# A change to a kernel

A Trainium2 kernel in raw Bass. Each change is traced through the code before it is run; then its result is given, and at the end why.

## The inputs

From the reference program:

~~~python
kernel_name = 'mk_decoder_preln_d1_seqx_r8_495d3c'
~~~

The reference program's inputs, by name, type and shape:

~~~text
x: float32 [4, 256, 256]
ctx_512: float32 [4, 256, 64]
L0_attn_Wqkv: float32 [768, 256]
L0_attn_Wout: float32 [256, 256]
L0_xattn_Wq: float32 [64, 64]
L0_xattn_Wk: float32 [64, 64]
L0_xattn_gamma_raw: float32 []
L0_ffn_gate_w: float32 [256, 64]
L0_ffn_bias: float32 [64]
L0_ffn_w_gate: float32 [64, 256, 96]
L0_ffn_w_up: float32 [64, 256, 96]
L0_ffn_w_down: float32 [64, 96, 256]
L0_ffn_ws_gate: float32 [256, 96]
L0_ffn_ws_up: float32 [256, 96]
L0_ffn_ws_down: float32 [96, 256]
~~~

## The kernel

This version passes the check below. Parts that the changes do not touch are left out, as marked.

~~~python
from contextlib import ExitStack
import numpy as np
import concourse.bass as bass
from concourse import mybir
F32 = mybir.dt.float32
BF16 = mybir.dt.bfloat16
I32 = mybir.dt.int32
ALU = mybir.AluOpType
ACT = mybir.ActivationFunctionType
AX = mybir.AxisListType.X
P = 128
B, S, E = 4, 256, 256
T = B * S
NT = T // P
TPB = S // P
H, D = 16, 16
# ... lines 17 to 19 left out
NE, KE, FF = 64, 6, 96
NG, KG = 8, 4
CAP = 2 * (2 * 128 * KE // NE)
CP = 64
# ... lines 24 to 30 left out
RA = 8
RP = 22
# ... lines 33 to 45 left out
EPS = 1e-5
NEG = -1e30
TERMS_Q = (0, 0, 0, 1, 1, 2)
TERMS_K = (0, 1, 2, 0, 1, 0)
KT = len(TERMS_Q) * D
HPC = P // D
STEPS = [(step[:-1] if step[0] not in "FGZ" else step[0], int(step[-1] if step[0] not in "FGZ" else step[1:])) for step in """
# ... lines 53 to 62 stand in the diff
AREAS = {"gen": [], "proj": [], "unit": [], "out": []}
# ... lines 64 to 73 stand in the diff
        AREAS["out"] += [(0, _b - 1), (1, _b - 1)]
    if _st[0] == "U":
        _n = int(_st[1])
        AREAS["unit"] += [(T_UNITS[_n], _b - 1)] * (_b >= 1) + [(S_UNITS[_n], _b)] * (_b < B)
# ... lines 78 to 83 stand in the diff
    slot_dram = nc.dram_tensor("slot_rows", [SLOTS, ROW], F32, kind="Internal").ap()
    z_dram = nc.dram_tensor("expert_rows", [T * 8, E], F32, kind="Internal").ap()
    with ExitStack() as ctx:
# ... lines 87 to 90 left out
        def sem(name):
            return ctx.enter_context(nc.semaphore(name))
        res = sb("res", [P, NT, E])
        rows = sb("rows", [P, NT, ROW])
        x3 = rows[:, :, 0:E]
        meta = rows[:, :, E:ROW].rearrange("p t (e v) -> p t e v", v=2)
        x3T = sb("x3T", [P, 2, T])
        adj = sb("adj", [P, NT, S])
        ring = sb("ring", [P, RA, 2, 2, 2, FF])
        ring_dn = sb("ring_dn", [P, RA, 2, E])
        identf = sb("identf", [P, P])
        identb = sb("identb", [P, P], BF16)
        tri = sb("tri", [P, P], BF16)
        ones = sb("ones", [P, P], BF16)
        gatew = sb("gatew", [P, 2, NE])
        wsgu = sb("wsgu", [P, 2, 2 * FF])
        wsdn = sb("wsdn", [FF, E])
        biasb = sb("biasb", [P, NE])
# ... lines 109 to 113 left out
        keep = sb("keep", [P, 4, NE])
        mv = sb("mv", [P, 3, TPB, 2])
        st6 = sb("st6", [P, TPB, 6])
        rstd = sb("rstd", [P, 3, TPB])
        srs = sb("srs", [P, TPB])
        gam = sb("gam", [P, 4])
        blank = sb("blank", [P, ROW])
        zero = blank[:, 0:E]
        cexp = sb("cexp", [P, 2])
        shift = sb("shift", [P, 3, TPB])
        grow = sb("grow", [P, TPB])
# ... lines 125 to 128 left out
        def cut(phase, *shape, dt=F32):
            n = int(np.prod(shape))
            words = n if dt != BF16 else (n + 1) // 2
            a = arena[:, at[phase]:at[phase] + words]
            at[phase] += words
            if dt != F32:
                a = a.bitcast(dt)
            names = "abcde"[:len(shape)]
            if len(shape) > 1:
                a = a.rearrange(f"p ({' '.join(names)}) -> p {' '.join(names)}",
                                **{k: v for k, v in zip(names[1:], shape[1:])})
            return a
        AT = "attention"
# ... lines 142 to 153 left out
        wo = cut(AT, 2, E)
        masks, masksT = cut(AT, P, dt=BF16), cut(AT, P, dt=BF16)
        sel = cut(AT, H, dt=BF16)
        late = ring[:, RA - 6:].rearrange("p r e c g f -> p (r e c g f)")[:, 0:H * S].bitcast(BF16).rearrange("p (a h s) -> p a h s", a=2, h=H)
# ... lines 158 to 167 left out
        onT = cut(AT, 2, S)
        rec = cut(AT, TPB, H)
        mix = otok
# ... lines 171 to 175 left out
        MO = "moe"
        score = cut(MO, NT, NE)
        sbias = cut(MO, NT, NE)
        hi1, lo1 = cut(MO, NT * NG, 4), cut(MO, NT * NG, 4)
        hi2, lo2, ta2, tb2 = (cut(MO, NT * NG, 2) for _ in range(4))
        hi3, lo3, ta3, tb3 = (cut(MO, NT * NG, 1) for _ in range(4))
        gsum = cut(MO, NT, 12)
# ... lines 183 to 189 stand in the diff
        eout = cut(MO, NT, NE + 2)
        selb = cut(MO, 2 * NT - 1, NE, dt=BF16)
        wsel = cut(MO, NT, NE)
        wsum = cut(MO, NT)
        kept = cut(MO, NT, NE)
        goal = cut(MO, NT, NE)
        rank = cut(MO, NT, NE)
# ... lines 197 to 217 left out
        unit = pb("unit", [P, 2, 1024])
        proj = pb("proj", [P, 1024])
        gen = pb("gen", [P, 512])
        outp = pb("outp", [P, 512])
# ... lines 222 to 236 left out
        full = {a: sem(f"{a}_full") for a in AREAS}
        free = {"gen": sem("gen_free"), "proj": sem("proj_free"), "out": sem("out_free"),
                "unit": [sem("unit_free0"), sem("unit_free1")]}
        ident_ready, pads_ready, const_ready, order_ready, pick_ready, moe_pads = (
            sem(n) for n in ("ident_ready", "pads_ready", "const_ready", "order_ready", "pick_ready", "moe_pads"))
# ... lines 242 to 247 stand in the diff
        x3_ready = sem("x3_ready")
        sel_ready, place_ready = sem("sel_ready"), sem("place_ready")
        sh_act = sem("sh_act")
        index_ready = sem("index_ready")
# ... lines 252 to 256 left out
        def filled(eng, area, name):
            eng.wait_ge(full[area], nth(area, name) + 1)
        def emptied(eng, area, name):
            n = nth(area, name)
            if area == "unit":
                eng.wait_ge(free["unit"][n % 2], n // 2 + 1)
            else:
                eng.wait_ge(free[area], n + 1)
        def unit_free(name):
            return free["unit"][nth("unit", name) % 2]
        def unit_at(name):
            return unit[:, nth("unit", name) % 2, :]
        def gate_up_weights(p):
            s = p % RP
            if s < RA:
                return ring[:, s].rearrange("p e c g f -> p e c (g f)")
            return ring2[:, s - RA, 0:8 * FF].rearrange("p (e c n) -> p e c n", e=2, c=2)
# ... lines 274 to 279 stand in the diff
            src = slot_dram[(2 * g + e) * PPG * CAP:(2 * g + e + 1) * PPG * CAP].rearrange("(s q) w -> s (q w)", q=PPG)
            eng.dma_start(xg[CP * e:CP * e + CAP, g % NX].rearrange("p q w -> p (q w)"), src).then_inc(slots_in[g % NX], 16)
        block = ctx.enter_context(nc.Block())
        @block.sync
        def _(sp):
# ... lines 285 to 299 left out
            def ring_fill(p):
                sp.dma_start(gate_up_weights(p).rearrange("p e c n -> p (e c n)"), w_gu[p]).then_inc(ring_in[p % RP], 16)
                sp.dma_start(down_weights(p)[0:FF].rearrange("p e n -> p (e n)"), w_dn[p]).then_inc(ring_in[p % RP], 16)
            def stack(b, j):
                sp.wait_ge((part0, part1, part2)[j], b + 1)
                for a, dst, terms in ((0, qst, TERMS_Q), (1, kst, TERMS_K)):
                    src = parts[b % 2][:, j, 2 * a:2 * a + 2, :].rearrange("p c s -> p (c s)")
                    for n, term in enumerate(terms):
# ... lines 308 to 314 stand in the diff
                        filled(sp, "unit", (T_UNITS[-1], b - 3))
                    for j in range(3):
                        stack(b, j)
                    if b == B - 1:
                        sp.wait_ge(zero_ready, 1)
                        sp.dma_start(slot_dram.rearrange("(a p) w -> p a w", p=P), blank[:, :].unsqueeze(1).broadcast_to((P, SLOTS // P, ROW))).then_inc(blank_out, 16)
# ... lines 321 to 333 stand in the diff
                slot_half(sp, g, 0)
            for p in range(NP - RP):
                sp.wait_ge(y_full, HOME[p] + 1)
# ... lines 337 to 354 left out
        def _(pe):
            mm = nc.tensor.matmul
            def claim(area, name):
                n = nth(area, name)
                if area == "unit":
                    if n >= 2:
                        pe.wait_ge(free["unit"][n % 2], n // 2)
                elif n >= 1:
                    pe.wait_ge(free[area], n)
# ... lines 364 to 465 left out
            def last_outputs(b):
# ... lines 467 to 478 stand in the diff
                for t in range(TPB):
                    for hg in range(4):
                        last = nc.tensor.transpose(proj[:, (4 * t + hg) * P:(4 * t + hg + 1) * P], oT[:, hg, t * P:(t + 1) * P], identf[:, :])
                last.then_inc(full["proj"], 1)
            def heads_by_dim(b):
                claim("gen", ("onT", b))
                emptied(pe, "proj", ("otok", b))
                for c in range(2):
                    for t in range(TPB):
# ... lines 488 to 516 stand in the diff
                for g in range(2):
# ... lines 518 to 520 left out
            def shared_out(n):
                area, to = (("unit", unit_at(("sd", 0))), ("proj", proj))[n]
                claim(area, ("sd", n))
                emptied(pe, "unit", ("sg", n))
                for j in range(4):
                    t = 4 * n + j
# ... lines 527 to 541 stand in the diff
            def tokens_in(n):
# ... lines 543 to 623 left out
        def _(sc):
            steps = [0]
            act_fn = nc.scalar.activation
            def link(ins):
                steps[0] += 1
                ins.then_inc(act_step, 1)
                sc.wait_ge(act_step, steps[0])
# ... lines 631 to 642 left out
            def gates(u):
                if u == 0:
                    sc.wait_ge(gamma_in, 16)
                    act_fn(gam[:, 1:2], gam[:, 0:1], ACT.Sigmoid).then_inc(gamma_sig, 1)
                act_fn(adj[:, 4 * u:4 * u + 4, :].rearrange("p t s -> p (t s)"), unit_at(("sim", u)), ACT.Sigmoid,
# ... lines 648 to 654 stand in the diff
            def rows_of(b):
                return res[:, TPB * b:TPB * b + TPB, :]
            def norm1(b):
                if b >= 2:
                    filled(sc, "gen", ("xnT", b - 2))
                spread(xn[:, b % 2], rows_of(b), "ln1", b).then_inc(xn_ready, 1)
# ... lines 661 to 671 stand in the diff
                nc.scalar.copy(xnT[:, b % 2].rearrange("p c s -> p (c s)"), gen[:, :]).then_inc(free["gen"], 1)
            def values(b):
# ... lines 674 to 712 left out
            def output_dims(b):
# ... lines 714 to 732 stand in the diff
                    run[stage](b)
# ... lines 734 to 764 left out
        def _(gp):
            steps = [0]
            def link(ins):
                steps[0] += 1
                ins.then_inc(pool_step, 1)
                gp.wait_ge(pool_step, steps[0])
# ... lines 771 to 775 left out
            gp.wait_ge(ident_ready, 1)
# ... lines 777 to 782 stand in the diff
                pool.tensor_scalar(nmean[:, :], mv[:, k, :, 0], -1.0, None, ALU.mult)
                link(pool.tensor_scalar(srs[:, :], mv[:, k, :, 1], EPS, None, ALU.add))
                link(pool.tensor_tensor(rstd[:, k, :], srs[:, :], cexp[:, 0:1].broadcast_to((P, TPB)), ALU.pow))
                if kind == "ln2":
                    link(pool.tensor_scalar(rstd[:, k, :], rstd[:, k, :], gam[:, 2:3], None, ALU.mult))
                    link(pool.tensor_scalar(grow[:, :], rstd[:, k, :], 1.0, None, ALU.add))
                pool.tensor_tensor(shift[:, k, :], nmean[:, :], rstd[:, k, :], ALU.mult).then_inc(norm_ready, 1)
                gp.wait_ge(norm_ready, n + 1)
# ... lines 791 to 847 left out
            def routing_constants(_):
# ... lines 849 to 852 left out
                link(pool.memset(gpick, NEG))
# ... lines 854 to 859 stand in the diff
            def place_rows(n):
                if n and len(placements) == NT * KE:
                    gp.wait_ge(blank_out, 16)
                for _ in range(min(n, len(placements))):
                    done = NT * KE - len(placements)
                    t, k = placements.pop(0)
                    if done < TPB * KE and done % 2 == 0 and 0 <= done // 2 - 1 < len(T_UNITS) - 1:
                        filled(gp, "unit", (T_UNITS[done // 2 - 1], B - 1))
                    gp.wait_ge(place_ready, [t0 <= t < t1 for t0, t1 in GROUPS].index(True) + 1)
# ... lines 869 to 875 stand in the diff
                    constants()
# ... lines 877 to 884 stand in the diff
            place_rows(TPB * KE)
            def scatter(p):
                gp.wait_ge(y_free, p + 1)
# ... lines 888 to 894 stand in the diff
                scatter(p)
        @block.vector
        def _(ve):
            steps = [0]
            v = nc.vector
            def mark(ins):
                steps[0] += 1
                ins.then_inc(dve_step, 1)
                return steps[0]
            def need(n):
                ve.wait_ge(dve_step, n)
            def link(ins):
                need(mark(ins))
# ... lines 908 to 941 left out
            def stats(kind, b, src):
                k = int(kind[2]) - 1
                if NORMS.index((kind, b)):
                    ve.wait_ge(var_ready, NORMS.index((kind, b)))
                ends = [mark(v.bn_stats(st6[:, t, :], src[:, t, :])) for t in range(TPB)]
                if kind == "ln1" and b:
                    ve.wait_ge(xn_ready, b)
                if kind == "ln3" and b:
                    ve.wait_ge(x3_ready, b)
                for t in range(TPB):
                    need(ends[t])
                    ins = v.bn_aggr(mv[:, k, t, :], st6[:, t, :])
                ins.then_inc(var_ready, 1)
# ... lines 955 to 962 left out
            def rows_of(b):
                return res[:, TPB * b:TPB * b + TPB, :]
            def adj_of(b):
                return adj[:, TPB * b:TPB * b + TPB, :]
# ... lines 967 to 980 left out
                v.tensor_tensor(qkc, pv, cosb.unsqueeze(1).broadcast_to((P, 4, S)), ALU.mult).then_inc(free["proj"], 1)
# ... lines 982 to 1003 left out
                    v.tensor_copy(nmT, genb[:, 0:S]).then_inc(free["gen"], 1)
            def maxima(i):
                def step(b):
                    if b == B:
                        return
                    key = S_UNITS[i]
                    _, t, u = key
                    n = P * (t + 1)
                    c = 1024 // n
                    filled(ve, "unit", (key, b))
                    v.tensor_reduce(nmax[:, t, c * u:c * u + c], unit_at((key, b)).rearrange("p (h k) -> p h k", k=n), axis=AX,
                                    op=ALU.max, negate=True).then_inc(unit_free((key, b)), 1)
                return step
            def shift_parts(b):
# ... lines 1018 to 1023 left out
                link(v.tensor_copy(nmp[:, :, 0:H], nmax))
                link(v.tensor_tensor(nmr, nmax, nmp[:, :, 0:H], ALU.subtract))
# ... lines 1026 to 1033 stand in the diff
                link(v.reciprocal(rec, ov[:, :, :, D]))
                if b >= 1:
# ... lines 1036 to 1054 stand in the diff
                ts = slice(t0, t1)
                gs = slice(t0 * NG, t1 * NG)
                if n == 0:
# ... lines 1058 to 1090 stand in the diff
                    yield
                need(done)
                done = mark(v.tensor_copy(gpick[:, ts, 0:KG], gtop[:, ts, 0:KG]))
                yield
                need(done)
                for t in range(t0, t1):
# ... lines 1097 to 1109 stand in the diff
                    yield
                need(done)
                done = mark(v.tensor_copy(epick[:, ts, 0:KE], etop[:, ts, 0:KE]))
# ... lines 1113 to 1126 left out
                done = mark(v.reduce_sum(wsum[:, ts], wsel[:, ts], axis=AX))
                yield
                need(done)
                done = mark(v.reciprocal(wsum[:, ts], wsum[:, ts]))
                yield
# ... lines 1132 to 1139 stand in the diff
                yield
# ... lines 1141 to 1153 stand in the diff
                v.tensor_scalar(place[:, ts], top8[:, ts], -1.0, float(FAR), ALU.mult, ALU.add).then_inc(place_ready, 1)
                yield
# ... lines 1156 to 1170 left out
                v.tensor_tensor(r, r, of, ALU.add).then_inc(free["proj"] if n else unit_free(("sd", 0)), 1)
# ... lines 1172 to 1194 left out
            def one_hot(q):
                v.tensor_scalar(hot[:, q, :], count, slot_token[:, q:q + 1], None, ALU.is_equal).then_inc(hot_ready, 1)
# ... lines 1197 to 1203 stand in the diff
                if stage == "G":
                    route_some(b)
# ... lines 1206 to 1267 left out
    return np.repeat(cos, HPC, axis=0), np.repeat(sin, HPC, axis=0)
def kernel(x, ctx_512, L0_attn_Wqkv, L0_attn_Wout, L0_xattn_Wq, L0_xattn_Wk, L0_xattn_gamma_raw, L0_ffn_gate_w, L0_ffn_bias,
# ... lines 1270 to 1278 left out
    ins = {
        "x": a(x).reshape(T, E),
        "cosT": cos, "sinT": sin,
        "ctxT": a(ctx_512).reshape(T, DC).T,
        "wxT": _np.stack([a(L0_xattn_Wq).T, a(L0_xattn_Wk).T]),
        "wqkvT": _np.concatenate([w.reshape(HPC, 2, D, E).transpose(1, 2, 0, 3).reshape(E, E) for w in wqk] + [a(L0_attn_Wqkv)[2 * E:]]).T,
# ... lines 1285 to 1295 left out
    for name, arr in ins.items():
        arr = _np.ascontiguousarray(arr)
        arrays[f"in_{name}"] = arr
        args.append(nc.dram_tensor(f"in_{name}", arr.shape, _mybir.dt.from_np(arr.dtype), kind="ExternalInput").ap())
    args.append(nc.dram_tensor("out_0", (T, E), _mybir.dt.float32, kind="ExternalOutput").ap())
# ... lines 1301 to 1303 left out
~~~

## The check

Each version is built for the chip and then run in the instruction-level simulator with its race detector on. The run must end, and the outputs must be finite and agree with the reference within bounds. A version can fail by a data race, a semaphore race, a deadlock, NaN or inf, wrong values, a read of memory that it has not written, or a refusal by the build. The simulator fills memory that was never written with NaN and refuses most reads of bytes that still belong to an earlier tile.

## Change 1, to the kernel above

~~~diff
--- before.py
+++ after.py
@@ -53,10 +53,10 @@
     A1a0 X00 X10 A1b0 X20 A1a1 F12 A1c0 A2a0 X21 A1b1 A2b0 F4 A1c1 A2c0 F8 X30 A2d0 MT0 A1a2 A2a1 F4 A1d0 F12 X31 A1b2
     A2b1 A1a3 A1d1 F5 U00 U10 F4 A2c1 F2 U20 U30 A2d1 A1c2 A2a2 U40 R0 F4 A2b2 U50 F1 A2c2 A1d2 A1b3 MS0 F5 A2d2 F7 MT1
     F11 A1c3 U01 D1a0 A2a3 U11 ME0 F3 U21 F7 U31 F1 D1a1 U41 F6 U51 F5 MS1 A2b3 A1d3 A2c3 ME1 F1 MT2 F5 D1b0 D1c0 U02 F7
-    D1d0 U12 A2d3 D1e0 U22 F5 U32 D20 U42 F1 D1a2 U52 F1 MS2 V0 F1 ME2 MT3 D1b1 F5 D1c1 D3a0 F6 D3b0 G9 U03 D1d1 G7 U13
-    F1 D1e1 G7 U23 G4 U33 D21 U43 Z2 F1 G5 Z1 G2 P0 U53 MS3 G5 D3a1 ME3 MT4 D1b2 F4 D3b1 Z3 D1c2 R1 G1 U04 F3 G13 Z1 D1d2
-    F1 Z3 U14 G2 U24 F3 D1e2 Z3 G16 U34 G5 F5 P1 U44 D22 U54 ME4 D1b3 G5 D1a3 Z1 D3a2 F1 D1c3 Z5 G5 D1d3 F2 Z4 F1 G2 D1e3
-    F1 Z2 F1 D3b2 G1 R2 Z1 G48 F1 D23 Z1 P2 Z5 D3a3 F1 D3b3 Z4 F1 R3 MS4 G1
+    D1d0 U12 A2d3 D1e0 U22 F5 U32 D20 U42 F1 D1a2 U52 F1 MS2 V0 F1 ME2 MT3 D1b1 F5 D1c1 N0 D3a0 F6 D3b0 H0 F4 U03 D1d1 F3 U13
+    F1 D1e1 F3 U23 G6 U33 D21 U43 G8 F1 U53 MS3 P0 N1 D3a1 ME3 MT4 D1b2 F4 G8 D3b1 Z2 H1 Z1 D1c2 F2 U04 F5 D1d2 F2 U14 F2
+    U24 F3 D1e2 Z2 R1 G14 U34 D22 Z4 F2 U44 G4 F2 U54 P1 ME4 N2 G4 Z3 D1b3 D3a2 F2 D1c3 D1a3 G4 D1d3 D3b2 R2 D1e3 Z4 G4 D23 Z4 G6 N3 G15 P2
+    D3a3 G4 D3b3 G8 Z4 R3 MS4
 """.split()]
 S_UNITS = [("S", 0, 0), ("S", 0, 1), ("S", 1, 0), ("S", 1, 1), ("S", 1, 2), ("S", 1, 3)]
 T_UNITS = [("T", 1, 0), ("T", 0, 0), ("T", 0, 1), ("T", 1, 1), ("T", 0, 2), ("T", 0, 3)]
@@ -64,10 +64,13 @@
 USES = {"A1b": ("gen", "xnT"), "A1d": ("gen", "v"), "D1a": ("gen", "aT"), "D1d": ("gen", "onT"), "D1e": ("gen", "att"),
         "D3a": ("gen", "x3T"), "D3b": ("gen", "lg"), "X0": ("proj", "QT"), "X1": ("unit", "KT"), "X2": ("unit", "sim"), "A1c": ("proj", "qk"), "D1b": ("proj", "otok"),
         "P": ("gen", "pos")}
+BESIDE = (("D3b", B - 2), ("D3b", B - 1))
+UNIT = (("D1a", B - 1), ("P", 1), ("P", 2))
+LATE = B - 2
 NORMS = []
 for _st, _b in STEPS:
     if _st in USES:
-        AREAS[USES[_st][0]].append((USES[_st][1], _b))
+        AREAS["out" if (_st, _b) in BESIDE else "unit" if (_st, _b) in UNIT else "proj" if (_st, _b) == ("D1e", B - 1) else USES[_st][0]].append((USES[_st][1], _b))
     NORMS += {"A1a": [("ln1", _b)], "D1e": [("ln2", _b)], "D2": [("ln3", _b)]}.get(_st, [])
     if _st == "MT" and _b >= 1:
         AREAS["gen"] += [("mT", _b - 1)]
@@ -78,6 +81,7 @@
 AREAS["unit"] += [("sg", 0), ("sg", 1), ("sd", 0)]
 AREAS["gen"] += [("pos", NG2 - 1)]
 AREAS["proj"] += [("sd", 1)]
+LOGITS = [("out" if ("D3b", n) in BESIDE else "gen", ("lg", n)) for n in range(B)]
 def nth(area, name):
     return AREAS[area].index(name)
 def decoder_kernel(nc, x, cosT, sinT, ctxT, wxT, wqkvT, woT, gamma, gate_w, bias, w_gu, w_dn, ws_gu, ws_dn, out):
@@ -183,7 +187,8 @@
         gtop = cut(MO, NT, 8)
         gpick = cut(MO, NT, 8)
         gout = cut(MO, NT, 12)
-        gpen = cut(MO, NT, NG)
+        twice = cut(MO, TPB, NG, 12)
+        pairs = cut(MO, TPB, NG, 4, 8)
         cand = cut(MO, NT, NE + 2)
         etop = cut(MO, NT, 8)
         epick = cut(MO, NT, 8)
@@ -242,6 +247,8 @@
         zero_ready, ones_ready = sem("zero_ready"), sem("ones_ready")
         gamma_sig, gamma_ready, vaug_ready = sem("gamma_sig"), sem("gamma_ready"), sem("vaug_ready")
         var_ready, norm_ready, spread_ready = sem("var_ready"), sem("norm_ready"), sem("spread_ready")
+        norm_late, x3_last, att_half, mix_scaled = sem("norm_late"), sem("x3_last"), sem("att_half"), sem("mix_scaled")
+        var_late, root_ready, group_ready = sem("var_late"), sem("root_ready"), sem("group_ready")
         xn_ready, shuffled, sin_done, roped, part0, rest_ready, part1, part2 = (
             sem(n) for n in ("xn_ready", "shuffled", "sin_done", "roped", "part0", "rest_ready", "part1", "part2"))
         shift_ready, sim_first, sim_ready, adj_row = (sem(n) for n in ("shift_ready", "sim_first", "sim_ready", "adj_row"))
@@ -274,6 +281,25 @@
         def down_weights(p):
             s = p % RP
             return ring_dn[:, s] if s < RA else ring2[:, s - RA, 8 * FF:].rearrange("p (e n) -> p e n", e=2)
+        def x3_made(eng, b):
+            if b < B - 1:
+                eng.wait_ge(x3_ready, b + 1)
+            else:
+                eng.wait_ge(x3_last, 1)
+        def normed(eng, kind, b):
+            n = NORMS.index((kind, b)) + 1
+            if kind != "ln1" and b >= LATE:
+                eng.wait_ge(norm_late, n - NORMS.index(("ln2", LATE)))
+            else:
+                eng.wait_ge(norm_ready, n)
+        def positions_at(n):
+            if ("P", n) in UNIT:
+                return "unit", unit_at(("pos", n))[:, 0:TPB * NE], unit_free(("pos", n))
+            return "gen", gen[:, 0:TPB * NE], free["gen"]
+        def attention_area(b):
+            return "proj" if b == B - 1 else "gen"
+        def attention_at(b, t):
+            return proj[:, 512 * t:512 * t + E] if b == B - 1 else gen[:, t * E:(t + 1) * E]
         def probs_at(key):
             return prob[:, T_UNITS.index(key), :]
         def slot_half(eng, g, e):
@@ -308,7 +334,9 @@
                         if term == j:
                             to = dst[b % 3][n * D:(n + 1) * D].rearrange("p (g c) s -> p g (c s)", c=2)
                             sp.dma_start(to, src).then_inc(stack_in[b], 16)
-            later = {("A2d", 1): range(0, 1), ("A2d", 2): range(1, RA - 6), ("D3a", 1): range(RA - 6, RA + 5), ("D3a", 3): range(RA + 5, RP)}
+            def fills(*pairs):
+                for p in pairs:
+                    ring_fill(p)
             for stage, b in STEPS:
                 if stage == "A2d":
                     if b >= 3:
@@ -321,13 +349,21 @@
                         zv = z_dram.rearrange("(t p k) n -> t p k n", p=P, k=8)
                         for t in range(NT):
                             sp.dma_start(zv[t, :, 0:KE, :], zero[:, :].unsqueeze(1).broadcast_to((P, KE, E))).then_inc(z_zeroed, 16)
-                if (stage, b) == ("D3a", 1):
+                if (stage, b) in (("A2d", 1), ("A2d", 2)):
+                    ring_fill(b - 1)
+                if (stage, b) == ("U5", 2):
+                    filled(sp, "unit", (T_UNITS[-1], 1))
+                    fills(RA, RA + 1, RA + 2)
+                if (stage, b) == ("U5", 3):
                     filled(sp, "unit", (T_UNITS[-1], 2))
+                    fills(*range(RA - 6, RA))
+                if (stage, b) == ("D1b", 3):
+                    filled(sp, "out", (1, 3))
                     sp.wait_ge(adj_row, B)
-                if (stage, b) == ("D3a", B - 1):
-                    filled(sp, "gen", ("att", B - 1))
-                for p in later.get((stage, b), ()):
-                    ring_fill(p)
+                    fills(RA + 3, RA + 4, *range(RA + 6, RP))
+                if (stage, b) == ("D1e", 3):
+                    filled(sp, "proj", ("att", B - 1))
+                    fills(RA + 5)
             for k in range(KE):
                 sp.wait_ge(placed[k], 16 * NT)
             for g in range(NX):
@@ -467,12 +503,13 @@
                 if b >= 1:
                     pv(b - 1, 3)
             def adjacency_turned(b):
-                claim("gen", ("aT", b))
+                area, to = ("unit", unit_at(("aT", b))) if b == B - 1 else ("gen", gen)
+                claim(area, ("aT", b))
                 pe.wait_ge(adj_row, b + 1)
                 for i in range(TPB):
                     for j in range(TPB):
-                        last = nc.tensor.transpose(gen[:, i * S + j * P:i * S + (j + 1) * P], adj[:, TPB * b + j, i * P:(i + 1) * P], identf[:, :])
-                last.then_inc(full["gen"], 1)
+                        last = nc.tensor.transpose(to[:, i * S + j * P:i * S + (j + 1) * P], adj[:, TPB * b + j, i * P:(i + 1) * P], identf[:, :])
+                last.then_inc(full[area], 1)
             def heads_by_token(b):
                 claim("proj", ("otok", b))
                 emptied(pe, "out", (1, b))
@@ -488,29 +525,33 @@
                         last = nc.tensor.transpose(gen[:, (2 * c + t) * P:(2 * c + t + 1) * P], otok[:, t, c * P:(c + 1) * P], identf[:, :])
                 last.then_inc(full["gen"], 1)
             def project_out(b):
-                claim("gen", ("att", b))
+                claim(attention_area(b), ("att", b))
                 emptied(pe, "gen", ("onT", b))
                 pe.wait_ge(wo_in, 16)
                 for t in range(TPB):
+                    to = attention_at(b, t)
                     for c in range(2):
-                        last = mm(gen[:, t * E:(t + 1) * E], onT[:, c, t * P:(t + 1) * P], wo[:, c, :], start=(c == 0), stop=(c == 1))
-                last.then_inc(full["gen"], 1)
+                        last = mm(to, onT[:, c, t * P:(t + 1) * P], wo[:, c, :], start=(c == 0), stop=(c == 1))
+                    if b == B - 1 and t == 0:
+                        last.then_inc(att_half, 1)
+                last.then_inc(full[attention_area(b)], 1)
             def transpose_x3(b):
                 claim("gen", ("x3T", b))
-                pe.wait_ge(x3_ready, b + 1)
+                x3_made(pe, b)
                 for c in range(2):
                     for t in range(TPB):
                         last = nc.tensor.transpose(gen[:, (2 * c + t) * P:(2 * c + t + 1) * P], x3[:, TPB * b + t, c * P:(c + 1) * P], identf[:, :])
                 last.then_inc(full["gen"], 1)
             def router(b):
-                claim("gen", ("lg", b))
+                area, to = LOGITS[b][0], outp if ("D3b", b) in BESIDE else gen
+                claim(*LOGITS[b])
                 emptied(pe, "gen", ("x3T", b))
                 pe.wait_ge(moe_in, 64)
                 for t in range(TPB):
                     for c in range(2):
                         g = TPB * b + t
-                        last = mm(gen[:, t * NE:(t + 1) * NE], x3T[:, c, g * P:(g + 1) * P], gatew[:, c, :], start=(c == 0), stop=(c == 1))
-                last.then_inc(full["gen"], 1)
+                        last = mm(to[:, t * NE:(t + 1) * NE], x3T[:, c, g * P:(g + 1) * P], gatew[:, c, :], start=(c == 0), stop=(c == 1))
+                last.then_inc(full[area], 1)
             def shared_in(n):
                 claim("unit", ("sg", n))
                 emptied(pe, "gen", ("x3T", 2 * n + 1))
@@ -527,15 +568,16 @@
                     last = mm(to[:, j * E:(j + 1) * E], hsh[0:FF, t * P:(t + 1) * P], wsdn[:, :], start=True, stop=True)
                 last.then_inc(full[area], 1)
             def positions(n):
-                claim("gen", ("pos", n))
+                area, to, _ = positions_at(n)
+                claim(area, ("pos", n))
                 pe.wait_ge(sel_ready, n + 1)
                 pe.wait_ge(order_ready, 1)
                 pe.wait_ge(pick_ready, 1)
                 sf = selb.rearrange("p t e -> p (t e)")
                 t0, t1 = GROUPS[n]
                 for j in range(t1):
-                    last = mm(gen[:, t0 * NE:t1 * NE], ones[:, :] if j else tri[:, :], sf[:, (NT - 1 - j + t0) * NE:(NT - 1 - j + t1) * NE], start=(j == 0), stop=(j == t1 - 1))
-                last.then_inc(full["gen"], 1)
+                    last = mm(to, ones[:, :] if j else tri[:, :], sf[:, (NT - 1 - j + t0) * NE:(NT - 1 - j + t1) * NE], start=(j == 0), stop=(j == t1 - 1))
+                last.then_inc(full[area], 1)
             def keep_clock(n, area=proj):
                 for _ in range(n):
                     mm(area[:, 0:384], ones[:, :], ones[:, :].unsqueeze(1).broadcast_to((P, 3, P)), start=True, stop=True)
@@ -648,7 +690,7 @@
                        scale=1.0 / (HC * (DC // HC) ** 0.5)).then_inc(unit_free(("sim", u)), 1)
             def spread(dst, src, kind, b):
                 k = int(kind[2]) - 1
-                sc.wait_ge(norm_ready, NORMS.index((kind, b)) + 1)
+                normed(sc, kind, b)
                 for t in range(TPB):
                     ins = act_fn(dst[:, t, :], src[:, t, :], ACT.Identity, bias=shift[:, k, t:t + 1], scale=rstd[:, k, t:t + 1])
                 return ins
@@ -661,11 +703,20 @@
             def mixing(b):
                 if b == 0:
                     sc.wait_ge(gamma_ready, 1)
-                sc.wait_ge(norm_ready, NORMS.index(("ln2", b)) + 1)
+                if b == B - 1:
+                    filled(sc, "gen", ("onT", b))
+                    emptied(sc, "unit", ("aT", b))
+                    sc.wait_ge(spread_ready, b)
+                    for t in range(TPB):
+                        act_fn(mix[:, t, :], adj[:, TPB * b + t, :], ACT.Copy, scale=gam[:, 3:4]).then_inc(mix_scaled, 1)
+                    return
+                normed(sc, "ln2", b)
                 for t in range(TPB):
                     ins = act_fn(mix[:, t, :], adj[:, TPB * b + t, :], ACT.Identity, bias=shift[:, 1, t:t + 1], scale=gam[:, 3:4])
                 ins.then_inc(spread_ready, 1)
             def moe_input(b):
+                if b == B - 1:
+                    return
                 spread(x3[:, TPB * b:TPB * b + TPB, :], rows_of(b), "ln3", b).then_inc(x3_ready, 1)
             def norm_dims(b):
                 filled(sc, "gen", ("xnT", b))
@@ -714,19 +765,19 @@
                 filled(sc, "gen", ("onT", b))
                 nc.scalar.copy(onT.rearrange("p c s -> p (c s)"), gen[:, :]).then_inc(free["gen"], 1)
             def x3_dims(b):
-                moe_input(b)
                 filled(sc, "gen", ("x3T", b))
                 nc.scalar.copy(x3T[:, :, b * S:(b + 1) * S], gen[:, :].rearrange("p (c s) -> p c s", c=2)).then_inc(free["gen"], 1)
             def scores(b):
                 if b == 0:
                     filled(sc, "gen", ("v", B - 1))
-                filled(sc, "gen", ("lg", b))
-                act_fn(score[:, TPB * b:TPB * b + TPB, :], gen[:, 0:TPB * NE].rearrange("p (t e) -> p t e", t=TPB), ACT.Sigmoid).then_inc(free["gen"], 1)
+                area, of = LOGITS[b][0], outp if ("D3b", b) in BESIDE else gen
+                filled(sc, *LOGITS[b])
+                act_fn(score[:, TPB * b:TPB * b + TPB, :], of[:, 0:TPB * NE].rearrange("p (t e) -> p t e", t=TPB), ACT.Sigmoid).then_inc(free[area], 1)
             def shared_silu(n):
                 filled(sc, "unit", ("sg", n))
                 act_fn(ssh[0:FF, n * 512:(n + 1) * 512], unit_at(("sg", n))[0:FF, 0:512], ACT.Silu).then_inc(sh_act, 1)
             run = {"X0": lambda b: copy_queries(), "X2": similarity, "X3": gates,
-                   "A1a": norm1, "D2": mixing, "A1b": norm_dims, "A1d": values, "A2b": first_part, "A2d": second_part, "ME": last_outputs,
+                   "A1a": norm1, "D2": mixing, "N": moe_input, "A1b": norm_dims, "A1d": values, "A2b": first_part, "A2d": second_part, "ME": last_outputs,
                    "D1d": output_dims, "D3a": x3_dims, "D3b": scores, **{f"U{n}": exponentials(n) for n in range(6)}}
             for stage, b in STEPS:
                 if stage in run:
@@ -777,6 +828,12 @@
             def inverse_root(kind, b):
                 n = NORMS.index((kind, b))
                 k = int(kind[2]) - 1
+                if kind != "ln1" and b >= LATE:
+                    late = n - NORMS.index(("ln2", LATE))
+                    gp.wait_ge(var_late, late + 1)
+                    gp.wait_ge({"ln2": spread_ready, "ln3": x3_ready}[kind], b)
+                    pool.tensor_tensor(rstd[:, k, :], srs[:, :], cexp[:, 0:1].broadcast_to((P, TPB)), ALU.pow).then_inc(root_ready, 1)
+                    return
                 gp.wait_ge(var_ready, n + 1)
                 if b >= 1:
                     gp.wait_ge({"ln1": xn_ready, "ln2": spread_ready, "ln3": x3_ready}[kind], b)
@@ -854,6 +911,18 @@
                 link(pool.memset(epick, 3 * NEG))
                 link(pool.memset(cand[:, :, NE:], 3 * NEG))
                 pool.memset(selb[:, 0:NT - 1, :], 0.0).then_inc(pick_ready, 1)
+            def group_sums(n):
+                ts = slice(TPB * n, TPB * n + TPB)
+                emptied(gp, *LOGITS[n])
+                if n >= 1:
+                    gp.wait_ge(place_ready, n)
+                g8 = score[:, ts].rearrange("p t (g j) -> p t g j", g=NG)
+                b8 = biasb[:, :].rearrange("p (g j) -> p g j", g=NG).unsqueeze(1).broadcast_to((P, TPB, NG, NE // NG))
+                pool.tensor_tensor(twice[:, :, :, 0:8], g8, b8, ALU.add)
+                link(pool.tensor_tensor(twice[:, :, :, 8:12], g8[:, :, :, 0:4], b8[:, :, :, 0:4], ALU.add))
+                for k in range(4):
+                    end = pool.tensor_tensor(pairs[:, :, :, k, :], twice[:, :, :, 0:8], twice[:, :, :, k + 1:k + 9], ALU.add)
+                end.then_inc(group_ready, 1)
             last_slot = gp.to_reg(SLOTS - 1)
             last_row = gp.to_reg(T * 8 - 1)
             placements = [(t, k) for t in range(NT) for k in range(KE)]
@@ -869,7 +938,7 @@
                     pool.indirect_dma_start(out=slot_dram, out_offset=bass.IndirectOffsetOnAxis(ap=place[:, t, k:k + 1], axis=0),
                                             in_=rows[:, t, :], in_offset=None, bounds_check=last_slot,
                                             oob_is_err=False).then_inc(placed[k], 16)
-            run = {"V": routing_constants, "Z": lambda n: place_rows(min(n, len(placements) - TPB * KE)), "A1a": lambda b: inverse_root("ln1", b), "A2a": times_sin, "A2b": rope_sum, "A2c": first_rest, "A2d": third_part,
+            run = {"H": group_sums, "V": routing_constants, "Z": lambda n: place_rows(min(n, len(placements) - TPB * KE)), "A1a": lambda b: inverse_root("ln1", b), "A2a": times_sin, "A2b": rope_sum, "A2c": first_rest, "A2d": third_part,
                    "D1e": lambda b: inverse_root("ln2", b), "D2": lambda b: inverse_root("ln3", b)}
             for stage, b in STEPS:
                 if (stage, b) == ("X0", 0):
@@ -877,8 +946,8 @@
                 if stage in run:
                     run[stage](b)
             place_rows(NT * KE - TPB * KE - (NT * KE - len(placements)))
-            gp.wait_ge(x3_ready, B)
-            filled(gp, "gen", ("att", B - 1))
+            gp.wait_ge(x3_last, 1)
+            filled(gp, "proj", ("att", B - 1))
             link(pool.memset(xgT, 0.0))
             link(pool.memset(rowi, FAR))
             pool.memset(wslot, 0.0).then_inc(moe_pads, 1)
@@ -888,7 +957,7 @@
                 pool.indirect_dma_start(out=z_dram, out_offset=bass.IndirectOffsetOnAxis(ap=rowi[:, p:p + 1], axis=0),
                                         in_=yrow[:, p % NY, :], in_offset=None, bounds_check=last_row,
                                         oob_is_err=False).then_inc(scattered[p % NY], 16)
-            gp.wait_ge(spread_ready, B)
+            gp.wait_ge(mix_scaled, TPB)
             pool.iota(count, pattern=[[1, T]], base=0, channel_multiplier=0, allow_small_or_imprecise_dtypes=True).then_inc(count_ready, 1)
             gp.wait_ge(z_zeroed, 16 * NT)
             for p in range(NS):
@@ -1026,8 +1095,9 @@
                 link(v.tensor_copy(nmp[:, :, H:2 * H], nmr))
                 v.tensor_tensor(nmp[:, :, 2 * H:3 * H], nmr, nmp[:, :, H:2 * H], ALU.subtract).then_inc(shift_ready, 1)
             def add_transposed(b):
-                filled(ve, "gen", ("aT", b))
-                v.tensor_tensor(adj_of(b), adj_of(b), gen[:, :].rearrange("p (t e) -> p t e", t=TPB), ALU.add).then_inc(free["gen"], 1)
+                area, of, done = ("unit", unit_at(("aT", b))[:, 0:512], unit_free(("aT", b))) if b == B - 1 else ("gen", gen[:, :], free["gen"])
+                filled(ve, area, ("aT", b))
+                v.tensor_tensor(adj_of(b), adj_of(b), of.rearrange("p (t e) -> p t e", t=TPB), ALU.add).then_inc(done, 1)
             def head_average(b):
                 filled(ve, "proj", ("otok", b))
                 ov = proj[:, :].rearrange("p (t h d) -> p t h d", t=TPB, d=32)
@@ -1036,19 +1106,88 @@
                     filled(ve, "gen", ("onT", b - 1))
                 v.tensor_tensor(otok.rearrange("p t (h d) -> p t h d", d=D), ov[:, :, :, 0:D],
                                 rec.unsqueeze(3).broadcast_to((P, TPB, H, D)), ALU.mult).then_inc(free["proj"], 1)
+            def variance_shifted(kind, b):
+                n = NORMS.index((kind, b))
+                k = int(kind[2]) - 1
+                ve.wait_ge(var_ready, n + 1)
+                if (kind, b) == ("ln2", LATE):
+                    ve.wait_ge(norm_ready, n)
+                v.tensor_scalar(srs[:, :], mv[:, k, :, 1], EPS, None, ALU.add).then_inc(var_late, 1)
+            def inverse_root(kind, b):
+                n = NORMS.index((kind, b)) - NORMS.index(("ln2", LATE))
+                k = int(kind[2]) - 1
+                ve.wait_ge(root_ready, n + 1)
+                if kind == "ln3":
+                    ve.wait_ge(x3_ready, b)
+                elif b == LATE:
+                    ve.wait_ge(spread_ready, b)
+                if kind == "ln2":
+                    need(mark(v.tensor_scalar(rstd[:, k, :], rstd[:, k, :], gam[:, 2:3], None, ALU.mult)))
+                    mark(v.tensor_scalar(grow[:, :], rstd[:, k, :], 1.0, None, ALU.add))
+                v.scalar_tensor_tensor(shift[:, k, :], mv[:, k, :, 0], -1.0, rstd[:, k, :], ALU.mult, ALU.mult).then_inc(norm_late, 1)
+                normed(ve, kind, b)
             def attention_residual(b):
-                filled(ve, "gen", ("att", b))
-                v.tensor_tensor(rows_of(b), rows_of(b), gen[:, :].rearrange("p (t e) -> p t e", t=TPB), ALU.add).then_inc(free["gen"], 1)
-                emptied(ve, "gen", ("att", b))
-                stats("ln2", b, rows_of(b))
+                if b < B - 1:
+                    filled(ve, "gen", ("att", b))
+                    v.tensor_tensor(rows_of(b), rows_of(b), gen[:, :].rearrange("p (t e) -> p t e", t=TPB), ALU.add).then_inc(free["gen"], 1)
+                    emptied(ve, "gen", ("att", b))
+                    stats("ln2", b, rows_of(b))
+                else:
+                    ve.wait_ge(var_ready, NORMS.index(("ln2", b)))
+                    ends = []
+                    for t in range(TPB):
+                        if t == 0:
+                            ve.wait_ge(att_half, 1)
+                        else:
+                            filled(ve, "proj", ("att", b))
+                        r = res[:, TPB * b + t, :]
+                        sum_ = v.tensor_tensor(r, r, attention_at(b, t), ALU.add)
+                        if t == 0:
+                            need(mark(sum_))
+                        else:
+                            sum_.then_inc(free["proj"], 1)
+                            emptied(ve, "proj", ("att", b))
+                        ends.append(mark(v.bn_stats(st6[:, t, :], r)))
+                    for t in range(TPB):
+                        need(ends[t])
+                        ins = v.bn_aggr(mv[:, 1, t, :], st6[:, t, :])
+                    ins.then_inc(var_ready, 1)
+                if b >= LATE:
+                    variance_shifted("ln2", b)
             def mixing(b):
-                ve.wait_ge(norm_ready, NORMS.index(("ln2", b)) + 1)
-                ve.wait_ge(spread_ready, b + 1)
+                if b >= LATE:
+                    inverse_root("ln2", b)
+                normed(ve, "ln2", b)
+                if b < B - 1:
+                    ve.wait_ge(spread_ready, b + 1)
+                    for t in range(TPB):
+                        r = res[:, TPB * b + t, :]
+                        end = mark(v.scalar_tensor_tensor(r, r, grow[:, t:t + 1], mix[:, t, :], ALU.mult, ALU.add))
+                    need(end)
+                else:
+                    ends = []
+                    for t in range(TPB):
+                        r = res[:, TPB * b + t, :]
+                        ends.append(mark(v.tensor_scalar(r, r, grow[:, t:t + 1], shift[:, 1, t:t + 1], ALU.mult, ALU.add)))
+                    for t in range(TPB):
+                        r = res[:, TPB * b + t, :]
+                        ve.wait_ge(mix_scaled, t + 1)
+                        need(ends[t])
+                        end = mark(v.tensor_tensor(r, r, mix[:, t, :], ALU.add))
+                    need(end)
+                stats("ln3", b, rows_of(b))
+                if b >= LATE:
+                    variance_shifted("ln3", b)
+            def moe_input(b):
+                if b >= LATE:
+                    inverse_root("ln3", b)
+                if b < B - 1:
+                    return
                 for t in range(TPB):
-                    r = res[:, TPB * b + t, :]
-                    end = mark(v.scalar_tensor_tensor(r, r, grow[:, t:t + 1], mix[:, t, :], ALU.mult, ALU.add))
-                need(end)
-                stats("ln3", b, rows_of(b))
+                    ins = v.tensor_scalar(x3[:, TPB * b + t, :], res[:, TPB * b + t, :], rstd[:, 2, t:t + 1], shift[:, 2, t:t + 1], ALU.mult, ALU.add)
+                    if t < TPB - 1:
+                        mark(ins)
+                ins.then_inc(x3_last, 1)
             def routing(n):
                 t0, t1 = GROUPS[n]
                 nt = t1 - t0
@@ -1058,33 +1197,40 @@
                     ve.wait_ge(stack_in[B - 1], 16 * 2 * len(TERMS_Q))
                     filled(ve, "gen", ("v", B - 1))
                     ve.wait_ge(pick_ready, 1)
-                emptied(ve, "gen", ("lg", (t1 - 1) // TPB))
-                done = mark(v.tensor_tensor(sbias[:, ts], score[:, ts], biasb[:, :].unsqueeze(1).broadcast_to((P, nt, NE)), ALU.add))
-                yield
-                g8 = sbias[:, ts].rearrange("p t (g j) -> p (t g) j", j=NE // NG)
-                need(done)
-                hi = mark(v.tensor_tensor(hi1[:, gs], g8[:, :, 0:4], g8[:, :, 4:8], ALU.max))
-                yield
-                lo = mark(v.tensor_tensor(lo1[:, gs], g8[:, :, 0:4], g8[:, :, 4:8], ALU.min))
-                yield
-                for h, l, ho, lw, ta, tb, w in ((hi1, lo1, hi2, lo2, ta2, tb2, 2), (hi2, lo2, hi3, lo3, ta3, tb3, 1)):
-                    h, l, ho, lw, ta, tb = (a[:, gs] for a in (h, l, ho, lw, ta, tb))
-                    need(hi)
-                    hi_next = mark(v.tensor_tensor(ho, h[:, :, 0:w], h[:, :, w:2 * w], ALU.max))
+                if n < LATE:
+                    ve.wait_ge(group_ready, n + 1)
+                    biased = twice[:, :, :, 0:8]
+                    done = mark(v.tensor_reduce(gsum[:, ts, 0:NG], pairs.rearrange("p t g k j -> p t g (k j)"), axis=AX, op=ALU.max))
                     yield
-                    v.tensor_tensor(ta, h[:, :, 0:w], h[:, :, w:2 * w], ALU.min)
+                else:
+                    emptied(ve, *LOGITS[n])
+                    done = mark(v.tensor_tensor(sbias[:, ts], score[:, ts], biasb[:, :].unsqueeze(1).broadcast_to((P, nt, NE)), ALU.add))
                     yield
+                    g8 = sbias[:, ts].rearrange("p t (g j) -> p (t g) j", j=NE // NG)
+                    need(done)
+                    hi = mark(v.tensor_tensor(hi1[:, gs], g8[:, :, 0:4], g8[:, :, 4:8], ALU.max))
+                    yield
+                    lo = mark(v.tensor_tensor(lo1[:, gs], g8[:, :, 0:4], g8[:, :, 4:8], ALU.min))
+                    yield
+                    for h, l, ho, lw, ta, tb, w in ((hi1, lo1, hi2, lo2, ta2, tb2, 2), (hi2, lo2, hi3, lo3, ta3, tb3, 1)):
+                        h, l, ho, lw, ta, tb = (a[:, gs] for a in (h, l, ho, lw, ta, tb))
+                        need(hi)
+                        hi_next = mark(v.tensor_tensor(ho, h[:, :, 0:w], h[:, :, w:2 * w], ALU.max))
+                        yield
+                        v.tensor_tensor(ta, h[:, :, 0:w], h[:, :, w:2 * w], ALU.min)
+                        yield
+                        need(lo)
+                        both = mark(v.tensor_tensor(tb, l[:, :, 0:w], l[:, :, w:2 * w], ALU.max))
+                        yield
+                        need(both)
+                        lo = mark(v.tensor_tensor(lw, ta, tb, ALU.max))
+                        hi = hi_next
+                        yield
+                    tg = lambda a: a[:, gs].rearrange("p (t g) o -> p t (g o)", t=nt)
                     need(lo)
-                    both = mark(v.tensor_tensor(tb, l[:, :, 0:w], l[:, :, w:2 * w], ALU.max))
+                    done = mark(v.tensor_tensor(gsum[:, ts, 0:NG], tg(hi3), tg(lo3), ALU.add))
                     yield
-                    need(both)
-                    lo = mark(v.tensor_tensor(lw, ta, tb, ALU.max))
-                    hi = hi_next
-                    yield
-                tg = lambda a: a[:, gs].rearrange("p (t g) o -> p t (g o)", t=nt)
-                need(lo)
-                done = mark(v.tensor_tensor(gsum[:, ts, 0:NG], tg(hi3), tg(lo3), ALU.add))
-                yield
+                    biased = sbias[:, ts].rearrange("p t (g j) -> p t g j", g=NG)
                 need(done)
                 for t in range(t0, t1):
                     done = mark(v.max(gtop[:, t, :], gsum[:, t, 0:NG]))
@@ -1097,13 +1243,11 @@
                     done = mark(v.match_replace(gout[:, t, :], gpick[:, t, :], gsum[:, t, :], -NEG))
                     yield
                 need(done)
-                done = mark(v.tensor_scalar(gpen[:, ts], gout[:, ts, 0:NG], -NEG / 10, NEG, ALU.is_lt, ALU.mult))
-                yield
-                need(done)
-                done = mark(v.tensor_tensor(cand[:, ts, 0:NE].rearrange("p t (g j) -> p t g j", g=NG),
-                                            sbias[:, ts].rearrange("p t (g j) -> p t g j", g=NG),
-                                            gpen[:, ts].unsqueeze(3).broadcast_to((P, nt, NG, NE // NG)), ALU.add))
-                yield
+                for t in range(nt):
+                    done = mark(v.scalar_tensor_tensor(cand[:, t0 + t, 0:NE].rearrange("p (g j) -> p g j", g=NG),
+                                                       gout[:, t0 + t, 0:NG].unsqueeze(2).broadcast_to((P, NG, NE // NG)), -NEG / 10,
+                                                       biased[:, t], ALU.subtract, ALU.min))
+                    yield
                 need(done)
                 for t in range(t0, t1):
                     done = mark(v.max(etop[:, t, :], cand[:, t, 0:NE]))
@@ -1132,8 +1276,9 @@
                 need(done)
                 v.scalar_tensor_tensor(meta[:, ts, :, 0], wsel[:, ts], SCALE, wsum[:, ts].unsqueeze(2).broadcast_to((P, nt, NE)), ALU.mult, ALU.mult)
                 yield
-                filled(ve, "gen", ("pos", n))
-                taken = gen[:, t0 * NE:t1 * NE].rearrange("p (t e) -> p t e", t=nt)
+                area, of, read = positions_at(n)
+                filled(ve, area, ("pos", n))
+                taken = of.rearrange("p (t e) -> p t e", t=nt)
                 held = mark(v.scalar_tensor_tensor(kept[:, ts], taken, float(CAP), chosen, ALU.is_lt, ALU.mult))
                 yield
                 aim = mark(v.scalar_tensor_tensor(goal[:, ts], taken, -float(PPG), ebase[:, :].unsqueeze(1).broadcast_to((P, nt, NE)), ALU.mult, ALU.add))
@@ -1141,13 +1286,13 @@
                 need(aim)
                 done = mark(v.tensor_tensor(goal[:, ts], goal[:, ts], kept[:, ts], ALU.mult))
                 yield
-                v.tensor_tensor_scan(fl(rank[:, ts]), fl(keep[:, 0:nt, :]), fl(kept[:, ts]), 0.0, ALU.mult, ALU.add).then_inc(free["gen"], 1)
+                v.tensor_tensor_scan(fl(rank[:, ts]), fl(keep[:, 0:nt, :]), fl(kept[:, ts]), 0.0, ALU.mult, ALU.add).then_inc(read, 1)
                 yield
                 need(done)
                 for t in range(t0, t1):
                     done = mark(v.max(top8[:, t, :], goal[:, t, :]))
                     yield
-                emptied(ve, "gen", ("pos", n))
+                emptied(ve, area, ("pos", n))
                 v.tensor_tensor(meta[:, ts, :, 1], rank[:, ts], tok8[:, ts].unsqueeze(2).broadcast_to((P, nt, NE)), ALU.add)
                 yield
                 need(done)
@@ -1197,7 +1342,7 @@
             pads()
             run = {"X1": lambda b: copy_keys(), "A1a": norm1_stats, "A2a": rope_products, "A2b": rope_sum, "A2c": first_rest, "A2d": third_part,
                    "MT": shifts_turned, "MS": shift_parts, "D1a": add_transposed, "D1c": head_average, "D1e": attention_residual,
-                   "D2": mixing, "R": route_next, **{f"U{n}": maxima(n) for n in range(6)}}
+                   "D2": mixing, "N": moe_input, "R": route_next, **{f"U{n}": maxima(n) for n in range(6)}}
             for stage, b in STEPS:
                 if stage == "F":
                     fill(b)
~~~

### Trace

1. Hunks in order.
   - STEPS: reordered, new stages H (Pool) and N (Scalar, Vector).
   - AREAS: `lg` 2 and 3 move to `outp`; `aT` 3 and `pos` 1, 2 to `unit`; `att` 3 to `proj`.
   - Arena: `gpen` goes, `twice` and `pairs` come.
   - Semaphores: norm_late, x3_last, att_half, mix_scaled, var_late, root_ready, group_ready.
   - Sync: ring fills split up.
   - PE: new destinations.
   - Scalar: `mixing(3)` only scales adj; `moe_input(3)` is dropped.
   - Pool: late norms do only the power; new `group_sums`; tail waits changed.
   - Vector: late norm arithmetic, split residual, x3 of block 3, routing with fewer yields for n < 2, `gpen` folded into one instruction.

2. Norm counts. NORMS is ln1 0..3, then ln2 0, ln3 0, ln2 1, ln3 1, ln2 2, ln3 2, ln2 3, ln3 3. Index of ("ln2", LATE) is 8. norm_ready therefore ends at 8, and `n - NORMS.index(("ln2", LATE))` gives norm_late waits 1, 2, 3, 4. var_late and root_ready are also 1..4. Each has one incrementing engine. Counts agree.

3. Is `srs` overwritten while Pool reads it? For ln2 2, `ve.wait_ge(norm_ready, n)` is 8, after Pool's ln3 1. For ln3 2 the Vector has passed root_ready 1 in `mixing(2)`. For ln2 3 it has passed root_ready 2, because N2 stands before D1e3. For ln3 3 it has passed root_ready 3. Closed.

4. `rstd` and `shift`. Pool writes rstd[1] for b=3 after var_late 3 and spread_ready 3; Scalar's last reader of the b=2 `shift` values gives spread_ready 3. Vector writes shift[1] at b=2 after spread_ready 2; at b=3 it already waited spread_ready 3 in `mixing(2)`. Plane 2 waits x3_ready b, given by N of b-1. `grow` is only marked, but the later `shift` instruction on the same queue carries norm_late, which `normed(ve, ...)` awaits; the Trainium skill gives VectorE a strict FIFO, and the wait sits on a later completion. Closed.

5. Cycle between engines at norm 2? Pool order is Z2 H1 Z1 D1e2 Z2 D22. Z2 and H1 need place_ready 1. Vector executes G6+G8+G8 = 22 routing pieces, then D1e2, whose waits (`att` 2, norm_ready 8) do not depend on Pool's Z2. Then comes R1. Yields for n=0: gsum 1, gtop 2, gpick 1, gout 2, cand 2, etop 2, epick 1 make 11. Left-out lines 1113-1126 hold the next ones, up to wsum. If they hold two match_replace yields, one for selb and one for wsel, the sum is 15 before wsum, and the whole is about 26. So four pieces remain at R1, and place_ready 1 depends on whether `route_next` drains the old generator. That body is left out, so nothing printed decides it. For n=1 the count before R2 is 14+4+4+4 = 26, exactly the whole.

6. Does PE block at P0 with Vector blocked behind it at MT4? P0 needs sel_ready 1; Vector has run 6+8 = 14 pieces before it. With the count of step 5 selb is the 14th. For P1 there are 14+4 = 18 pieces, enough. For n=2 the old path costs 11 more, so selb is the 25th; G4+G4+G6+G15 = 29 before P2. The wait for `pos` follows piece 18 or 29, so Vector does not reach it before the PE step. All three fit, subject to the left-out lines.

7. Placements. Z2+Z1+Z2+Z4+Z3 = 12, the block of t 0 and 1. Waits on T_UNITS index 0 (done 2), 1 (done 4), 2 and 3 (done 6, 8), 4 (done 10) all follow U04, U14, U24, U34, U44 without needing later Pool work from PE. The next Z4 needs place_ready 2, complete by R2 ahead of D1e3. Closed.

8. PSUM claims. `unit` after U54: pos 1, aT 3, pos 2, then sg 0. The steps run P1, D1a3, P2 in that order, and each is freed once through `unit_free`. `out`: MT4's entries, lg 2, lg 3. `proj`: otok 3, att 3, sd 1. The `att` halves start at columns 0 and 512, separate 2 KiB banks, so Vector's read of bank 0 after att_half does not meet PE's write of bank 1, which the skill's PSUM page would make a collision. `last.then_inc` on t=0 goes only to att_half. The pos free is on the scan, after both readers of `taken`. Closed for the printed code.

9. `keep_clock` writes `proj[:, 0:384]` by default, without a claim. Could one run while `att` 3 waits in proj? Its callers are in lines 582-623, left out. Not decided.

10. Group sums. `twice` is 12 wide; k=3 reads 4:12, in range. Cyclic distances 1..4 cover all pairs of 8, so the maximum is the top-two sum. `pairs` is reused at H1 only after place_ready 1, beyond Vector's last read. Pool operands are SBUF with three free dims, as Vector's old cand add had. `score` is ready by `emptied(gp, *LOGITS[n])`. For cand, chosen groups give 9e29 min biased = biased; others give about -1e29, still below every real candidate and above 3*NEG; 32 real candidates exceed KE=6. Values hold.

11. Arena growth is 192+512-64 = 640 words, 2560 bytes per partition. The total cannot be formed. H0 follows V0 on Pool and scores(0), which waits for `v` 3; whether V0 also waits for the last stack DMAs is in left-out lines 849-852.

12. Block 3 mixing. Scalar writes `mix`, which is `otok`, after `filled(sc, "gen", ("onT", b))`, when PE has read otok, and after aT 3 was added to adj. Copy with a [P,1] scale and immediate bias fits the skill's func(scale*in+bias). Vector computes r*grow+shift, waits mix_scaled t+1 and its own mark, then adds: the same sum up to rounding. Pool's iota waits mix_scaled 2, after both adj reads.

13. x3 of block 3 is written by Vector; the second write carries x3_last and PE awaits it in `x3_made`. Pool's tail uses it too. Score order: Scalar N precedes D3a for every b, replacing the dropped call.

14. Ring fills: 0, 1, 8..10, 2..7, 11, 12, 14..21, 13 give all 22 once. U52 comes after A2d3, so no stack DMA is held up. T_UNITS[-1] of block 1 frees stack buffer 1, which block 3 (slot 0) does not reuse. The exact aliases of ring2 are left out; the split by T 1, T 2, `out` (1, 3), adj_row and att 3 matches lifetimes. F pieces before D1a3 are 42 from D3a0, against 24 before, so adj row 3 is no later.

15. Weighing: no printed line breaks. The riskiest new access is Vector's `srs` write shared with Pool, closed by `ve.wait_ge(norm_ready, n)` and root_ready. Remaining doubt lies in the draining by `route_next` (a hang), the ring aliases and `keep_clock` (a race). The exact fit of the yield counts 14, 18, 26 and 29 speaks for a consistent schedule. The forecast is a pass.

Verdict before the run: it passes the check (chance of passing: 73 in 100).

### Result

The version deadlocked.

~~~text
DeadlockException: Deadlock detected!
simulate(): machine quiescent with 6 timeline(s) still parked — deadlock:
  Core 0: PE waits for ACT, ACT waits for PE.
  Core 0: PE is stuck at I-1198 (EventSemaphore, just before kernel.py:543): gen_free (Sem179) is 20 and must be >= 21. ACT I-2169 (TensorCopy, kernel.py:769) would add 1, but ACT is stuck at it; 9 more instructions would add to it.
  Core 0: ACT is stuck at I-2169 (TensorCopy, kernel.py:769): gen_full (Sem175) is 21 and must be >= 22. PE I-1202 (Matmult, kernel.py:543) would add 1, but comes 4 instructions after I-1198, where PE is stuck; 8 more instructions would add to it.
  Core 0: SP is stuck at I-163 (EventSemaphore, just before kernel.py:327): out_full (Sem178) is 5 and must be >= 8. PE I-1212 (Matmult, kernel.py:476) would add 1, but comes 13 instructions after I-1198, where PE is stuck; 4 more instructions would add to it.
  Core 0: PL is stuck at I-2599 (DMACopy, kernel.py:938): place_ready (Sem219) is 0 and must be >= 1. DVE I-3476 (TensorScalarPtr, kernel.py:1299) would add 1, but comes 81 instructions after I-3339, where DVE is stuck; 2 more instructions would add to it.
  Core 0: DVE is stuck at I-3339 (EventSemaphore, just before kernel.py:1073): gen_full (Sem175) is 21 and must be >= 23. PE I-1202 (Matmult, kernel.py:543) would add 1, but comes 4 instructions after I-1198, where PE is stuck; 8 more instructions would add to it.
~~~

## Trying a fix

Line 543 is transpose_x3(1). Counting `gen` entries in STEPS, `pos` 0 is index 20, `x3T` 1 is 21, `mT` 3 is 22. PE lacks free 21, the release of `pos` 0 by Vector's scan. Vector has run only G6 and G8, then waits at MT4 (line 1073) for gen_full 23, which PE gives later. The new STEPS line set this off by putting the next G8 after MT4. Also, place_ready has three increments left for four groups: likely R1 abandons routing(0), given 22 of its 26 pieces. Repair must publish `pos` 0 after `mT` 3 and complete group 0 before R1. Moving P0 behind MT4 keeps the intended placement of the G work; G12 supplies the four pieces. P1 and P2 use `unit`; groups 1 and 2 get 26 and 37 pieces.

~~~diff
--- before.py
+++ after.py
@@ -55,5 +55,5 @@
     F11 A1c3 U01 D1a0 A2a3 U11 ME0 F3 U21 F7 U31 F1 D1a1 U41 F6 U51 F5 MS1 A2b3 A1d3 A2c3 ME1 F1 MT2 F5 D1b0 D1c0 U02 F7
     D1d0 U12 A2d3 D1e0 U22 F5 U32 D20 U42 F1 D1a2 U52 F1 MS2 V0 F1 ME2 MT3 D1b1 F5 D1c1 N0 D3a0 F6 D3b0 H0 F4 U03 D1d1 F3 U13
-    F1 D1e1 F3 U23 G6 U33 D21 U43 G8 F1 U53 MS3 P0 N1 D3a1 ME3 MT4 D1b2 F4 G8 D3b1 Z2 H1 Z1 D1c2 F2 U04 F5 D1d2 F2 U14 F2
+    F1 D1e1 F3 U23 G6 U33 D21 U43 G8 F1 U53 MS3 N1 D3a1 ME3 MT4 P0 D1b2 F4 G12 D3b1 Z2 H1 Z1 D1c2 F2 U04 F5 D1d2 F2 U14 F2
     U24 F3 D1e2 Z2 R1 G14 U34 D22 Z4 F2 U44 G4 F2 U54 P1 ME4 N2 G4 Z3 D1b3 D3a2 F2 D1c3 D1a3 G4 D1d3 D3b2 R2 D1e3 Z4 G4 D23 Z4 G6 N3 G15 P2
     D3a3 G4 D3b3 G8 Z4 R3 MS4
~~~

Scalar frees `x3T` 1, Vector frees `mT` 3, and only then PE claims `pos` 0. G12 runs pieces 15 to 26, so the scan frees `gen` before `lg` 1 and place_ready reaches 1 before R1. The message's ten remaining gen_free increments include that scan, which puts it within 22 pieces and the placement within 26. Remaining risks are left-out code: `route_next`, `keep_clock`, arena aliases and the total space, where a hidden race could still show. Chance of passing: 77 in 100.

The patched version passed the check.

The pass confirms that no engine parks; the patched version was not run on a chip. P0 behind MT4 cures the cycle and gives up filling `pos` 0 before `x3T` 1. "Repair must publish `pos` 0 after `mT` 3" is too strong: enough G pieces ahead of MT4 in the Vector's stream would also release it. That R1 abandons routing(0), and so "within 22 pieces", guesses at left-out `route_next`.

## Why change 1 failed

The deciding rule comes from the code: `pe.wait_ge(free[area], n)` on one in-order stream per engine. An engine must not wait for a later fill of `gen` before its own instruction that frees an earlier one.

The passing kernel kept to this: all the 39 pieces that it ran before R1 stood ahead of MT4. They also left room for all of routing(0). If `route_next` drops an unfinished generator, every group's pieces have to fit before the next R.

The waits are real semaphore waits that no timing satisfies, so a chip would hang too (not run); the hang-debugging page lists unsatisfiable waits as a cause.

The trace in hindsight. Step 6 asked the right question, whether the Vector sits blocked at MT4. It closed on "P0 needs sel_ready 1" and "All three fit". It tested what PE needs to fill `pos` 0, never what PE needs next: the release of it. Step 8 checked `unit`, `out` and `proj`, but not `gen`. Step 7 says that all the placement waits follow their U steps. The first does not: `Z1` stands before `U04` in the list, so Pool waits there for a later PE step. That wait is not part of the reported cycle.

Printed yields sufficed. For n=0, at least 10 come before `epick`'s, then wsum, reciprocal and the weights make 13, and `kept`, `goal` and the product make 16. The scan is thus piece 17 or later, while only 14 run before MT4. Step 6 itself put the `pos` wait after piece 18.

Step 15 took exact piece counts as evidence of a consistent schedule. One of those counts is false: between R2 and P2 the list holds G4, G6 and G15, 25 pieces and not 29, because step 6 counted again the G4 before R2 that step 5 had given to n=1. By the trace's own count selb is the 25th piece, so P2 still fits. Step 5 also let the Vector execute all 22 pieces before D1e2, although the last G8 stands behind the wait at MT4. It rightly left open whether `route_next` drains the four missing pieces; the patched version supplies them and no longer depends on that.

To carry over. When a hand-written step list is reordered, index every claim of each single-buffered PSUM area. For each claim, check that the consumer's releasing instruction precedes, in that consumer's own stream, any wait on a later fill of the same area.
